# Moving the fp16 high-half copies off GpSimd: attention probabilities to VectorE in phase A, expert activations to ScalarE in phase B

A Trainium2 kernel in raw Bass, reviewed for correctness before it was run.

## The reference

~~~python
import numpy as np
import jax
import jax.numpy as jnp
def _softmax(x, axis=-1):
    return jax.nn.softmax(x, axis=axis)
def _gelu(x):
    return jax.nn.gelu(x, approximate=True)
def _silu(x):
    return jax.nn.silu(x)
def _sigmoid(x):
    return jax.nn.sigmoid(x)
def _layernorm(x, axis=-1, eps=1e-05):
    m = jnp.mean(x, axis=axis, keepdims=True)
    v = jnp.var(x, axis=axis, keepdims=True)
    return (x - m) / jnp.sqrt(v + eps)
def _scatter_add(tgt, idx, src, axis=0):
    return tgt.at[idx].add(src)
def _segment_sum(src, seg, n):
    return jax.ops.segment_sum(src, seg, n)
kernel_name = 'mk_vit_tower_d1_tok_img768_r4_f0a727'
def setup_inputs(seed: int=0):
    np.random.seed(seed)
    _w = jnp.asarray
    def _rec_inputs():
        import jax
        import jax.numpy as jnp
        _rk = jax.random.key(seed)
        x = -0.000356955 + 1 * jax.random.normal(jax.random.fold_in(_rk, 1), (64, 3, 224, 224), jnp.float32)
        return x
    x = _rec_inputs()
    def _L0_tok_setup():
        import jax, jax.numpy as jnp
        import numpy as np
        C, H, W = (3, 224, 224)
        P = 14
        PS = H // P
        PATCH_DIM = C * PS * PS
        HIDDEN = 192
        def patchify(images):
            n = images.shape[0]
            x = images.reshape(n, C, P, PS, P, PS)
            x = x.transpose(0, 2, 4, 1, 3, 5)
            return x.reshape(n, P * P, PATCH_DIM)
        key = jax.random.key(seed)
        k1, k2, k3 = jax.random.split(key, 3)
        images = jax.random.normal(k1, (128, C, H, W), dtype=jnp.float32)
        bound = 1.0 / np.sqrt(PATCH_DIM)
        W_lin = jax.random.uniform(k2, (HIDDEN, PATCH_DIM), minval=-bound, maxval=bound, dtype=jnp.float32)
        b_lin = jax.random.uniform(k3, (HIDDEN,), minval=-bound, maxval=bound, dtype=jnp.float32)
        cls_token = jnp.ones((1, HIDDEN), dtype=jnp.float32)
        return {'images': images, 'W_lin': W_lin, 'b_lin': b_lin, 'cls_token': cls_token}
    _L0_tok_all = _L0_tok_setup()
    _L0_tok_in = {k: v for k, v in _L0_tok_all.items() if k in ('W_lin', 'b_lin', 'cls_token')}
    del _L0_tok_all
    def _L0_attn_setup():
        import jax, jax.numpy as jnp
        import numpy as np
        B, N, C = (8, 256, 192)
        H = 12
        D = C // H
        SCALE = D ** (-0.5)
        EPS = 1e-05
        def _layer_norm(x):
            mean = x.mean(-1, keepdims=True)
            var = ((x - mean) ** 2).mean(-1, keepdims=True)
            return (x - mean) / jnp.sqrt(var + EPS)
        key = jax.random.key(seed)
        k1, k2, k3 = jax.random.split(key, 3)
        x = jax.random.normal(k1, (B, N, C), dtype=jnp.float32)
        qkv_weight = jax.random.normal(k2, (3 * C, C), dtype=jnp.float32) * C ** (-0.5)
        proj_weight = jax.random.normal(k3, (C, C), dtype=jnp.float32) * C ** (-0.5)
        return {'x': x, 'qkv_weight': qkv_weight, 'proj_weight': proj_weight}
    _L0_attn_all = _L0_attn_setup()
    _L0_attn_in = {k: v for k, v in _L0_attn_all.items() if k in ('qkv_weight', 'proj_weight')}
    del _L0_attn_all
    def _L0_ffn_setup():
        import jax, jax.numpy as jnp
        import numpy as np
        from jax import lax
        DIM = 192
        INTER = 128
        E = 8
        G = 4
        TOPK_G = 2
        TOPK = 2
        ROUTE_SCALE = 1.0
        def _gate(x2, gate_weight, gate_bias):
            T = x2.shape[0]
            scores = jax.nn.sigmoid(x2 @ gate_weight.T)
            s = scores + gate_bias
            sv = s.reshape(T, G, E // G)
            top2, _ = lax.top_k(sv, 2)
            group_scores = top2.sum(-1)
            _, gidx = lax.top_k(group_scores, TOPK_G)
            gmask = jnp.zeros((T, G), bool).at[jnp.arange(T)[:, None], gidx].set(True)
            masked = jnp.where(gmask[:, :, None], sv, -jnp.inf).reshape(T, E)
            _, idx = lax.top_k(masked, TOPK)
            w = jnp.take_along_axis(scores, idx, axis=1)
            w = w / (w.sum(-1, keepdims=True) + 1e-06) * ROUTE_SCALE
            return (w, idx)
        key = jax.random.key(seed)
        ks = jax.random.split(key, 9)
        s = 1.0 / np.sqrt(DIM)
        si = 1.0 / np.sqrt(INTER)
        return {'x': jax.random.normal(ks[0], (4, 1024, DIM), jnp.float32), 'gate_weight': jax.random.uniform(ks[1], (E, DIM), jnp.float32, -s, s), 'gate_bias': jnp.zeros((E,), jnp.float32), 'w1': jax.random.uniform(ks[2], (E, INTER, DIM), jnp.float32, -s, s), 'w2': jax.random.uniform(ks[3], (E, DIM, INTER), jnp.float32, -si, si), 'w3': jax.random.uniform(ks[4], (E, INTER, DIM), jnp.float32, -s, s), 'sw1': jax.random.uniform(ks[5], (INTER, DIM), jnp.float32, -s, s), 'sw2': jax.random.uniform(ks[6], (DIM, INTER), jnp.float32, -si, si), 'sw3': jax.random.uniform(ks[7], (INTER, DIM), jnp.float32, -s, s)}
    _L0_ffn_all = _L0_ffn_setup()
    _L0_ffn_in = {k: v for k, v in _L0_ffn_all.items() if k in ('gate_weight', 'gate_bias', 'w1', 'w2', 'w3', 'sw1', 'sw2', 'sw3')}
    del _L0_ffn_all
    return {'x': x, 'L0_tok_W_lin': _L0_tok_in['W_lin'], 'L0_tok_b_lin': _L0_tok_in['b_lin'], 'L0_tok_cls_token': _L0_tok_in['cls_token'], 'L0_attn_qkv_weight': _L0_attn_in['qkv_weight'], 'L0_attn_proj_weight': _L0_attn_in['proj_weight'], 'L0_ffn_gate_weight': _L0_ffn_in['gate_weight'], 'L0_ffn_gate_bias': _L0_ffn_in['gate_bias'], 'L0_ffn_w1': _L0_ffn_in['w1'], 'L0_ffn_w2': _L0_ffn_in['w2'], 'L0_ffn_w3': _L0_ffn_in['w3'], 'L0_ffn_sw1': _L0_ffn_in['sw1'], 'L0_ffn_sw2': _L0_ffn_in['sw2'], 'L0_ffn_sw3': _L0_ffn_in['sw3']}
def reference(x, L0_tok_W_lin, L0_tok_b_lin, L0_tok_cls_token, L0_attn_qkv_weight, L0_attn_proj_weight, L0_ffn_gate_weight, L0_ffn_gate_bias, L0_ffn_w1, L0_ffn_w2, L0_ffn_w3, L0_ffn_sw1, L0_ffn_sw2, L0_ffn_sw3):
    import jax
    import jax.numpy as jnp
    def _L0_tok_ref(images, W_lin, b_lin, cls_token):
        import jax, jax.numpy as jnp
        import numpy as np
        C, H, W = (3, 224, 224)
        P = 14
        PS = H // P
        PATCH_DIM = C * PS * PS
        HIDDEN = 192
        def patchify(images):
            n = images.shape[0]
            x = images.reshape(n, C, P, PS, P, PS)
            x = x.transpose(0, 2, 4, 1, 3, 5)
            return x.reshape(n, P * P, PATCH_DIM)
        patches = patchify(images)
        hidden = jnp.einsum('npd,hd->nph', patches, W_lin) + b_lin
        n = images.shape[0]
        cls = jnp.broadcast_to(cls_token[None], (n, 1, HIDDEN))
        return jnp.concatenate([cls, hidden], axis=1)
    def _L0_attn_ref(x, qkv_weight, proj_weight):
        import jax, jax.numpy as jnp
        import numpy as np
        B, N, C = (8, 256, 192)
        H = 12
        D = C // H
        SCALE = D ** (-0.5)
        EPS = 1e-05
        def _layer_norm(x):
            mean = x.mean(-1, keepdims=True)
            var = ((x - mean) ** 2).mean(-1, keepdims=True)
            return (x - mean) / jnp.sqrt(var + EPS)
        Bx, Nx, Cx = x.shape
        qkv = x @ qkv_weight.T
        qkv = qkv.reshape(Bx, Nx, 3, H, D).transpose(2, 0, 3, 1, 4)
        q, k, v = (qkv[0], qkv[1], qkv[2])
        q = _layer_norm(q) * SCALE
        k = _layer_norm(k)
        attn = jnp.einsum('bhnd,bhmd->bhnm', q, k)
        attn = jax.nn.softmax(attn, axis=-1)
        out = jnp.einsum('bhnm,bhmd->bhnd', attn, v)
        out = out.transpose(0, 2, 1, 3).reshape(Bx, Nx, Cx)
        return out @ proj_weight.T
    def _L0_ffn_ref(x, gate_weight, gate_bias, w1, w2, w3, sw1, sw2, sw3):
        import jax, jax.numpy as jnp
        import numpy as np
        from jax import lax
        DIM = 192
        INTER = 128
        E = 8
        G = 4
        TOPK_G = 2
        TOPK = 2
        ROUTE_SCALE = 1.0
        def _gate(x2, gate_weight, gate_bias):
            T = x2.shape[0]
            scores = jax.nn.sigmoid(x2 @ gate_weight.T)
            s = scores + gate_bias
            sv = s.reshape(T, G, E // G)
            top2, _ = lax.top_k(sv, 2)
            group_scores = top2.sum(-1)
            _, gidx = lax.top_k(group_scores, TOPK_G)
            gmask = jnp.zeros((T, G), bool).at[jnp.arange(T)[:, None], gidx].set(True)
            masked = jnp.where(gmask[:, :, None], sv, -jnp.inf).reshape(T, E)
            _, idx = lax.top_k(masked, TOPK)
            w = jnp.take_along_axis(scores, idx, axis=1)
            w = w / (w.sum(-1, keepdims=True) + 1e-06) * ROUTE_SCALE
            return (w, idx)
        B, S, D = x.shape
        x2 = x.reshape(-1, D)
        T = x2.shape[0]
        weights, indices = _gate(x2, gate_weight, gate_bias)
        cw = jnp.zeros((T, E), x.dtype).at[jnp.arange(T)[:, None], indices].add(weights)
        h1 = jnp.einsum('td,eid->tei', x2, w1)
        h3 = jnp.einsum('td,eid->tei', x2, w3)
        h = jax.nn.silu(h1) * h3
        y = jnp.einsum('tei,edi,te->td', h, w2, cw)
        z = jax.nn.silu(x2 @ sw1.T) * (x2 @ sw3.T) @ sw2.T
        return (y + z).reshape(B, S, D)
    h = _L0_tok_ref(x, L0_tok_W_lin, L0_tok_b_lin, L0_tok_cls_token)
    h = h + _L0_attn_ref(_layernorm(h, axis=-1), L0_attn_qkv_weight, L0_attn_proj_weight)
    h = h + _L0_ffn_ref(_layernorm(h, axis=-1), L0_ffn_gate_weight, L0_ffn_gate_bias, L0_ffn_w1, L0_ffn_w2, L0_ffn_w3, L0_ffn_sw1, L0_ffn_sw2, L0_ffn_sw3)
    return h
_drawn_inputs = setup_inputs
def setup_inputs(seed=0):
    import zlib
    import numpy as np
    out = dict(_drawn_inputs(seed))
    spreads = {'L0_tok_cls_token': (1.0, 0.2), 'L0_ffn_gate_bias': (0.0, 0.1)}
    factors = {}
    for name, (base, spread) in spreads.items():
        noise = np.random.default_rng([zlib.crc32(name.encode()), seed]).standard_normal(out[name].shape)
        drawn = base * np.exp(spread * noise) if base else spread * noise
        out[name] = jnp.asarray(drawn.astype(out[name].dtype))
    for name, factor in factors.items():
        out[name] = (out[name] * factor).astype(out[name].dtype)
    return out
~~~

## The kernel before

This version passed the check below.

Parts that the change does not touch are left out, as marked.

~~~python
from contextlib import ExitStack
import concourse.bass as bass
from concourse import mybir
F32 = mybir.dt.float32
F16 = mybir.dt.float16
ACT = mybir.ActivationFunctionType
ALU = mybir.AluOpType
AX = mybir.AxisListType
IMAGES = 64
CHANNELS, SIDE, GRID = 3, 224, 14
PS = SIDE // GRID
PATCHES = GRID * GRID
TOKENS = PATCHES + 1
PCHUNKS = CHANNELS * PS * PS // 128
TR = 99
SLOTS = 2 * TR
KEYS = (TR - 1, TR)
C = 192
KC = C // 2
HEADS, D = 12, 16
PAIRS = HEADS // 2
GROUPS = 2 * PAIRS
QB = 64
TRIO = 3
TRIOS = HEADS // TRIO
TB = TRIO * (2 * D + 1)
EXPERTS, INTER = 8, 128
NE = EXPERTS + 1
EGROUPS = 4
TOTAL = IMAGES * TOKENS
LANES = 4
GT = 128 * LANES
FULL = TOTAL // GT
REST = (TOTAL - FULL * GT) // LANES
SX = 64.0
SW = 256.0
SS = SX * SW
SV = 16.0
SQ = 16.0
SA = 64.0
EPS = 1e-5
UNROLL = 4
def wait(eng, sem, value):
    if isinstance(value, int) and value <= 0:
        return
    eng.wait_ge(sem, value)
def settle(eng, settled):
    eng.sem_inc(settled, 1)
class Index:
    def __init__(self, i, c, unroll=UNROLL, limit=IMAGES):
        self.i, self.c, self.unroll, self.limit = i, c, unroll, limit
    def back(self, d):
        return Index(self.i, self.c - d, self.unroll, self.limit)
    @property
# ... lines 55 to 64 left out
def vit_layer(nc, xp, w_lin, bias_cls, w_qkv, w_proj, w_gate, gate_bias, w13, w2,
              ident, before4, before8, out):
    hidden_dram = nc.dram_tensor("hidden_dram", [IMAGES, TOKENS, C], F32).ap()
    with ExitStack() as ctx:
        def sb(name, shape, dt=F32):
            return ctx.enter_context(nc.sbuf_tensor(name, shape, dt))
        def sem(name):
            return ctx.enter_context(nc.semaphore(name))
        with ExitStack():
# ... lines 74 to 139 left out
            with nc.Block() as block:
# ... lines 141 to 148 left out
                def _(act):
                    for n, (f, hi, _, _) in enumerate(weights):
                        act.wait_ge(w_loaded[n], 16)
                        if n == 1:
                            act.wait_ge(w_centred, 3)
                        act.activation(hi[:], f[:], ACT.Copy, scale=SW).then_inc(w_hi_done, 1)
                    act.wait_ge(consts_loaded, 16 * len(others))
                    act.activation(id16[:], id32[:], ACT.Copy).then_inc(consts_set, 1)
                @block.vector
                def _(dve):
# ... lines 159 to 193 left out
def phase_a(nc, xp, hidden_dram, sem, bufs):
    (lin_hi, lin_lo, qkv_hi, qkv_lo, proj_hi, proj_lo, id32, id16, biascls, minus_half, xin, x_hi, x_lo,
     h, stats, meanvar, h_rstd, h_vareps, xnorm, xT_hi, xT_lo, qk_sq, qk_var, qk_vareps, qk_rstd,
     qk_norm, qk_split, qT, kT, v_f, v, prob, prob_hi, prob_lo, oT, o_sum, o_rden, o_norm, onT_hi, onT_lo, h2) = (
        bufs[n] for n in (
            "lin_hi lin_lo qkv_hi qkv_lo proj_hi proj_lo id32 id16 biascls minus_half xin x_hi x_lo "
            "h stats meanvar h_rstd h_vareps xnorm xT_hi xT_lo qk_sq qk_var qk_vareps qk_rstd "
            "qk_norm qk_split qT kT v_f v prob prob_hi prob_lo oT o_sum o_rden o_norm onT_hi onT_lo h2").split())
    with ExitStack() as ctx:
        def ps(name, shape, dt=F32):
            return ctx.enter_context(nc.psum_tensor(name, shape, dt))
# ... lines 205 to 213 left out
        qk_ps = ps_qk[0:TR, 0:2 * C].rearrange("p (h d) -> p h d", d=D)
        TRP = TR + 1
        qkT_ps = ps_qkT[:, 0:PAIRS * TRP].rearrange("p (b s) -> p b s", s=TRP)
        sc = [b[:, 0:2 * SLOTS].rearrange("p (h s) -> p h s", h=2) for b in ps_sc]
        oT_ps = [b[0:TB, 0:2 * SLOTS].rearrange("p (g s) -> p g s", g=2) for b in ps_o]
        x_in = [sem(f"x_in{p}") for p in range(2)]
        h2_out = [sem(f"h2_out{p}") for p in range(2)]
        hid_done, xT_done, qk_done, v_done = sem("hid_done"), sem("xT_done"), sem("qk_done"), sem("v_done")
        qkT_done, sc_done, av_done = sem("qkT_done"), sem("sc_done"), sem("av_done")
        otok_done, onT_done, proj_done = sem("otok_done"), sem("onT_done"), sem("proj_done")
        xhi_done, xThi_done, sq_done, exp_done = sem("xhi_done"), sem("xThi_done"), sem("sq_done"), sem("exp_done")
        qkT_out, vf_done, oT_out, onThi_done = sem("qkT_out"), sem("vf_done"), sem("oT_out"), sem("onThi_done")
        xlo_done, h_done, stats_done, mv_done = sem("xlo_done"), sem("h_done"), sem("stats_done"), sem("mv_done")
        xnorm_done, xTlo_done, qkvar_done, qknorm_done = (
            sem("xnorm_done"), sem("xTlo_done"), sem("qkvar_done"), sem("qknorm_done"))
        plo_done = sem("plo_done")
        o_read, rden_done, onorm_done, onTlo_done, h2_done = (
            sem("o_read"), sem("rden_done"), sem("onorm_done"), sem("onTlo_done"), sem("h2_done"))
        hve_done, hrstd_done, qkve_done, qkrstd_done = (
            sem("hve_done"), sem("hrstd_done"), sem("qkve_done"), sem("qkrstd_done"))
        qksplit_done, phi_done, qkhi_done = sem("qksplit_done"), sem("phi_done"), sem("qkhi_done")
        vhi_done, vsplit_done = sem("vhi_done"), sem("vsplit_done")
        def run(fori, step):
            first = 2
            for k in range(first * UNROLL):
                step(Index(0, k))
            with fori(first, IMAGES // UNROLL) as i:
                for c in range(UNROLL):
                    step(Index(i, c))
            for k in range(IMAGES, IMAGES + 4):
                step(Index(0, k))
        block = ctx.enter_context(nc.Block())
        @block.sync
        def _(sp):
            def load(n):
                p = n.mod(2)
# ... lines 250 to 259 left out
            def step(k):
                if k.active():
                    load(k)
                if k.back(5).active():
                    store(k.back(5))
            run(sp.Fori, step)
            store(Index(0, IMAGES - 1))
# ... lines 267 to 269 left out
        def _(pe):
# ... lines 271 to 298 left out
            def qk(n, t):
# ... lines 300 to 302 left out
                wait(pe, qknorm_done, n.times(2, t))
                from_xT(ps_qk[0:TR, 0:2 * C], t, slice(0, 2 * C)).then_inc(qk_done, 1)
            def values(n, embedded):
                if embedded.active():
# ... lines 307 to 310 left out
            def transpose_qk(n, t, w):
                if w == 0:
                    wait(pe, qksplit_done, n.times(2, t + 1))
                wait(pe, qkT_out, n.times(4, 2 * t + w))
                part = qk_split[t][:, w * HEADS:(w + 1) * HEADS, :].rearrange("p (b h) e -> p b (h e)", h=2)
# ... lines 316 to 318 left out
            def scores(n, j):
                p, pair, m = n.mod(2), j // 2, j % 2
                if j == 0:
                    wait(pe, qkT_out, n.times(4, 4))
                wait(pe, exp_done, n.times(GROUPS, j - 1))
                for hh in range(2):
                    last = pe.matmul(sc[j % 2][0:KEYS[m], hh, :], kT[p][hh][:, pair, m * TR:m * TR + KEYS[m]],
                                     qT[p][:, pair, :], start=True, stop=True)
                last.then_inc(sc_done, 1)
            def attend(n, pair):
# ... lines 329 to 331 left out
                for hh in range(2):
# ... lines 333 to 335 left out
                    if hh == 0:
                        wait(pe, plo_done, n.times(GROUPS, 2 * pair + 2))
                    dst = oT_ps[trio // 2][:, trio % 2, :]
                    for m in range(2):
# ... lines 340 to 342 left out
                        last = pe.matmul(dst, own, prob_lo[r][rows, hh, :], start=False,
                                         stop=(place == TRIO - 1 and m == 1))
                last.then_inc(av_done, 1)
            def o_by_token(n, t):
                if t == 0:
# ... lines 348 to 362 left out
            def step(k):
                n1, n2, n3, n4 = (k.back(d) for d in (1, 2, 3, 4))
                for slot in range(PAIRS):
# ... lines 366 to 381 left out
                    if slot == 1 and n4.active():
                        if n2.active():
                            wait(pe, xThi_done, n2.times(1, 1))
                            wait(pe, xTlo_done, n2.times(1, 1))
                        o_by_token(n4, 0)
                    if slot == 2 and n4.active():
                        o_by_token(n4, 1)
                    if slot == 3 and n4.active():
                        wait(pe, onorm_done, n4.times(1, 1))
                        transpose_tokens(o_norm, onT_done)
                    if slot == 4 and n2.active():
# ... lines 393 to 395 left out
                    if slot == 5 and n1.active():
                        if n4.active():
                            wait(pe, h2_done, n4.times(1, 1))
                        elif n2.active():
                            wait(pe, xThi_done, n2.times(1, 1))
                            wait(pe, xTlo_done, n2.times(1, 1))
                        wait(pe, xnorm_done, n1.times(1, 1))
                        transpose_tokens(xnorm, xT_done)
            run(pe.Fori, step)
        @block.scalar
        def _(act):
            def split_x(n):
                p = n.mod(2)
                wait(act, x_in[p], n.halves(16, 16))
                wait(act, hid_done, n.times(1, -1))
                act.activation(x_hi[p][:], xin[p][:], ACT.Copy, scale=SX).then_inc(xhi_done, 1)
            def xT_out(n):
                wait(act, xT_done, n.times(1, 1))
                wait(act, v_done, n.times(1))
                act.activation(xT_hi[:], feat, ACT.Copy, scale=SX).then_inc(xThi_done, 1)
            def square(n, t):
                wait(act, qk_done, n.times(2, t + 1))
                wait(act, qkvar_done, n.times(2, t))
                act.activation(qk_sq[:], qk_ps, ACT.Square, scale=1.0 / SS).then_inc(sq_done, 1)
            def qkT_copy(n, t, w):
                wait(act, qkT_done, n.times(4, 2 * t + w + 1))
                if t == 0:
                    wait(act, sc_done, n.times(GROUPS, -GROUPS))
                cols = slice(t * TR, (t + 1) * TR)
                if w == 0:
                    act.activation(qT[n.mod(2)][:, :, cols], qkT_ps[:, :, 0:TR], ACT.Copy).then_inc(qkT_out, 1)
                else:
                    for hh in range(2):
# ... lines 429 to 436 left out
            def oT_copy(n, b):
                wait(act, av_done, n.times(PAIRS, 3 * b + 3))
                wait(act, otok_done, n.times(2))
                act.activation(oT[:, 2 * b:2 * b + 2, :], oT_ps[b], ACT.Copy).then_inc(oT_out, 1)
            def exponent(n, j):
                rows = slice(0, KEYS[j % 2])
                wait(act, sc_done, n.times(GROUPS, j + 1))
                wait(act, plo_done, n.times(GROUPS, j - 3))
                act.activation(prob[j % 4][rows], sc[j % 2][rows], ACT.Exp,
                               scale=D ** -0.5 / (SQ * SQ)).then_inc(exp_done, 1)
            def onT_out(n):
                wait(act, onT_done, n.times(1, 1))
                wait(act, proj_done, n.times(1))
                act.activation(onT_hi[:], feat, ACT.Copy, scale=SX).then_inc(onThi_done, 1)
            def step(k):
                n1, n2, n3, n4 = (k.back(d) for d in (1, 2, 3, 4))
# ... lines 453 to 475 left out
        def _(dve):
# ... lines 477 to 482 left out
            def hidden(n):
# ... lines 484 to 491 left out
                wait(dve, stats_done, n.times(2, 2))
                settle(dve, settled)
                for t in range(2):
                    dve.bn_aggr(meanvar[:, t, :], stats[:, t, :]).then_inc(mv_done, 1)
# ... lines 496 to 499 left out
                    last = dve.tensor_scalar(xnorm[:, t, :], h[n.mod(4)][:, t, :], meanvar[:, t, 0:1],
                                             h_rstd[:, t:t + 1], ALU.subtract, ALU.mult)
                last.then_inc(xnorm_done, 1)
            def xT_out(n):
                wait(dve, xThi_done, n.times(1, 1))
                dve.scalar_tensor_tensor(out=xT_lo[:], in0=feat, scalar=SX, in1=xT_hi[:],
                                         op0=ALU.mult, op1=ALU.subtract).then_inc(xTlo_done, 1)
            def qk_variance(n, t):
                wait(dve, sq_done, n.times(2, t + 1))
                dve.tensor_reduce(qk_var[:], qk_sq[:], AX.X, ALU.add).then_inc(qkvar_done, 1)
            def qk_normalise(n, t):
                wait(dve, qkrstd_done, n.times(2, t + 1))
                wait(dve, qksplit_done, n.times(2, t - 1))
                dve.tensor_tensor(qk_norm[t][:], qk_ps, qk_rstd[:].unsqueeze(2).broadcast_to([TR, 2 * HEADS, D]),
                                  ALU.mult).then_inc(qknorm_done, 1)
            def prob_rest(n, j):
                rows, r = slice(0, KEYS[j % 2]), j % 4
                wait(dve, phi_done, n.times(GROUPS, j + 1))
                dve.tensor_tensor(prob_lo[r][rows], prob[r][rows], prob_hi[r][rows],
                                  ALU.subtract).then_inc(plo_done, 1)
            def o_out(n, t):
                wait(dve, otok_done, n.times(2, t + 1))
                trios = ps_tr[0:TR, 0:TRIOS * TB].rearrange("p (g e) -> p g e", e=TB)
                dve.reciprocal(o_rden[:, t, :].rearrange("p (g i) -> p g i", i=TRIO),
                               trios[:, :, TRIO * 2 * D:TB]).then_inc(rden_done, 1)
                parts = trios[:, :, 0:TRIO * 2 * D].rearrange("p g (i two d) -> p g i d two", two=2, d=D)
                dve.tensor_reduce(o_sum[:, t, :, :].rearrange("p (g i) d -> p g i d", i=TRIO), parts,
                                  AX.X, ALU.add).then_inc(o_read, 1)
            def o_normalise(n):
                wait(dve, rden_done, n.times(2, 2))
                wait(dve, o_read, n.times(2, 2))
# ... lines 531 to 533 left out
                                  o_rden[:].rearrange("p t h -> p (t h)").unsqueeze(2)
                                  .broadcast_to([TR, 2 * HEADS, D]), ALU.mult).then_inc(onorm_done, 1)
            def onT_out(n):
                wait(dve, onThi_done, n.times(1, 1))
                dve.scalar_tensor_tensor(out=onT_lo[:], in0=feat, scalar=SX, in1=onT_hi[:],
                                         op0=ALU.mult, op1=ALU.subtract).then_inc(onTlo_done, 1)
            def residual(n):
                p = n.mod(2)
                wait(dve, proj_done, n.times(1, 1))
                wait(dve, h2_out[p], n.halves(32))
                dve.scalar_tensor_tensor(out=h2[p][:], in0=tok, scalar=1.0 / SS, in1=h[n.mod(4)][:],
                                         op0=ALU.mult, op1=ALU.add).then_inc(h2_done, 1)
            def step(k):
                n1, n2, n3, n4 = (k.back(d) for d in (1, 2, 3, 4))
                for slot in range(PAIRS):
                    for j in range(2):
                        if slot == 0 and n4.active():
                            prob_rest(n4, GROUPS - 2 + j)
                        if slot > 0 and n3.active():
                            prob_rest(n3, 2 * slot - 2 + j)
                    if n2.active():
                        if slot == 0:
                            qk_variance(n2, 0)
                            qk_normalise(n2, 0)
                        if slot == 1:
                            qk_variance(n2, 1)
                            qk_normalise(n2, 1)
                    if n4.active():
                        if slot == 1:
                            o_out(n4, 0)
                        if slot == 2:
                            o_out(n4, 1)
                            o_normalise(n4)
                        if slot == 4:
                            onT_out(n4)
                        if slot == 5:
                            residual(n4)
                    if n1.active():
                        if slot == 3:
                            hidden(n1)
                        if slot == 4:
                            norm_hidden(n1)
                        if slot == 5:
                            xT_out(n1)
                    if k.active() and slot == 5:
                        split_x(k)
            run(dve.Fori, step)
        @block.gpsimd
        def _(pool):
            settled = sem("pool_settled_a")
            def h_rstds(n):
                wait(pool, mv_done, n.times(2, 2))
# ... lines 586 to 597 left out
            def split_qk(n, t):
                wait(pool, qknorm_done, n.times(2, t + 1))
                wait(pool, qkT_done, n.times(4, 2 * t - 2))
                f, s = qk_norm[t], qk_split[t]
                q, k = slice(0, HEADS), slice(HEADS, 2 * HEADS)
                settle(pool, settled)
                pool.tensor_copy(s[:, :, 0:D], f[:]).then_inc(qkhi_done, 1)
                pool.tensor_copy(s[:, q, D:2 * D], f[:, q, :])
                pool.tensor_copy(s[:, k, 2 * D:3 * D], f[:, k, :])
                wait(pool, qkhi_done, n.times(2, t + 1))
                pool.tensor_tensor(s[:, q, 2 * D:3 * D], f[:, q, :], s[:, q, 0:D], ALU.subtract)
                pool.tensor_tensor(s[:, k, D:2 * D], f[:, k, :], s[:, k, 0:D],
                                   ALU.subtract).then_inc(qksplit_done, 1)
            def split_v(n):
                p = n.mod(2)
                wait(pool, vf_done, n.times(1, 1))
                wait(pool, av_done, n.times(PAIRS, -PAIRS))
                settle(pool, settled)
                own = [v_at(p, t, 0) for t in range(2)]
                rest = [v_at(p, t, D) for t in range(2)]
                for t in range(2):
                    f = v_f[:, t].rearrange("p (g i) d -> p g i d", i=TRIO)
                    pool.tensor_copy(own[t], f).then_inc(vhi_done, 1)
                wait(pool, vhi_done, n.times(2, 2))
                for t in range(2):
                    f = v_f[:, t].rearrange("p (g i) d -> p g i d", i=TRIO)
                    last = pool.tensor_tensor(rest[t], f, own[t], ALU.subtract)
                last.then_inc(vsplit_done, 1)
            def v_at(p, t, plus):
                tile = v[p][:, t, :, :]
                return bass.AP(tensor=tile.tensor, offset=tile.offset + plus,
                               ap=[[tile.ap[0][0], TR], [TRIO * TB, TRIOS], [TB + 2 * D, TRIO], [1, D]])
            def prob_first(n, j):
                rows, r = slice(0, KEYS[j % 2]), j % 4
                wait(pool, exp_done, n.times(GROUPS, j + 1))
                wait(pool, av_done, n.times(PAIRS, j // 2 - 1))
                settle(pool, settled)
                pool.tensor_copy(prob_hi[r][rows], prob[r][rows]).then_inc(phi_done, 1)
            def step(k):
                n1, n2, n3 = (k.back(d) for d in (1, 2, 3))
                for slot in range(PAIRS):
                    if n3.active():
                        prob_first(n3, 2 * slot)
                        prob_first(n3, 2 * slot + 1)
                    if n2.active() and slot < 2:
                        qk_rstds(n2, slot)
                        split_qk(n2, slot)
                    if n1.active() and slot == 4:
                        h_rstds(n1)
                    if n2.active() and slot == 5:
                        split_v(n2)
            run(pool.Fori, step)
def phase_b(nc, hidden_dram, out, sem, sb, bufs):
    w13_hi, w13_lo, w2_hi, w2_lo, gate_hi, gate_lo, id32, gbias, bef4, bef8, minus_half = (
        bufs[n] for n in "w13_hi w13_lo w2_hi w2_lo gate_hi gate_lo id32 gbias bef4 bef8 minus_half".split())
    with ExitStack() as ctx:
        def ps(name, shape, dt=F32):
            return ctx.enter_context(nc.psum_tensor(name, shape, dt))
        T, E, G = LANES, EXPERTS, EGROUPS
# ... lines 657 to 664 left out
        act1 = [sb(f"act1{p}", [INTER, GT]) for p in range(2)]
        inner = [sb(f"inner{p}", [INTER, GT]) for p in range(2)]
        in_hi = [sb(f"in_hi{p}", [INTER, GT], F16) for p in range(2)]
        in_lo = [sb(f"in_lo{p}", [INTER, GT], F16) for p in range(2)]
        half = sb("half", [128, T, E])
# ... lines 670 to 677 left out
        masked = sb("masked", [128, T, E])
        cmp8 = sb("cmp8", [128, T, E, E])
        eq8 = sb("eq8", [128, T, E, E])
        rank8 = sb("rank8", [128, T, E])
        wsel = sb("wsel", [128, T, E])
        den = sb("den", [128, T])
        rden = sb("rden", [128, T])
        comb = [sb(f"comb{p}", [128, T, E]) for p in range(2)]
        ps_h1 = [ps(f"ps_h1{b}", [128, 512]) for b in range(2)]
        ps_h3 = [ps(f"ps_h3{b}", [128, 512]) for b in range(2)]
        ps_y = [ps(f"ps_y{b}", [128, 512]) for b in range(2)]
        ps_x = [ps(f"ps_x{k}", [128, 512]) for k in range(2)]
        acc_in = [sem(f"acc_in{p}") for p in range(2)]
        acc_out = [sem(f"acc_out{p}") for p in range(2)]
        yT_done, gate_done, inner_done, y_done = sem("yT_done"), sem("gate_done"), sem("inner_done"), sem("y_done")
        yThi_done, tanh_done, silu_done = sem("yThi_done"), sem("tanh_done"), sem("silu_done")
        bst_done, bmv_done, bnorm_done, yTlo_done = (
            sem("bst_done"), sem("bmv_done"), sem("bnorm_done"), sem("yTlo_done"))
        route_step, route_done = sem("route_step"), sem("route_done")
        mul_done, inlo_done, acc_done = sem("mul_done"), sem("inlo_done"), sem("acc_done")
        bve_done, brstd_done, inhi_done = sem("bve_done"), sem("brstd_done"), sem("inhi_done")
        tokens_in = hidden_dram.rearrange("n t c -> (n t) c")
        tokens_out = out.rearrange("n t c -> (n t) c")
        LAST = FULL
        GROUPS_B = FULL + 1
        def rows_of(g):
            return REST if g.known and g.i * 2 + g.c == LAST else 128
        def full(dram):
            return dram[0:FULL * GT].rearrange("(g p t) c -> g p t c", p=128, t=T)
        def part(dram, g):
            if rows_of(g) == 128:
                return full(dram)[g.times(1)]
            return dram[FULL * GT:TOTAL].rearrange("(p t) c -> p t c", t=T)
        def run(fori, body):
            def at(i, c):
                return Index(i, c, 2, GROUPS_B)
# ... lines 714 to 721 left out
        def _(sp):
            def load(g):
                p = g.mod(2)
                wait(sp, acc_out[p], g.halves(16))
                sp.dma_start(acc[p][0:rows_of(g)], part(tokens_in, g)).then_inc(acc_in[p], 16)
            def store(g):
                p = g.mod(2)
                wait(sp, acc_done, g.times(2 * NE, 2 * NE))
                sp.dma_start(part(tokens_out, g), acc[p][0:rows_of(g)]).then_inc(acc_out[p], 16)
            load(Index(0, 0, 2, GROUPS_B))
            def body(g):
# ... lines 733 to 739 left out
        def _(pe):
            def transposes(g):
                R = rows_of(g)
                wait(pe, bnorm_done, g.times(1, 1))
                wait(pe, tanh_done, g.times(1))
                for k in range(2):
                    for t in range(T):
# ... lines 747 to 749 left out
            def gate(g):
                R, p = rows_of(g), g.mod(2)
                wait(pe, yThi_done, g.times(2, 2))
                wait(pe, yTlo_done, g.times(2, 2))
                for t in range(T):
# ... lines 755 to 761 left out
            def inner_products(g, e):
                N, p, b = T * rows_of(g), g.mod(2), (g.c + e) % 2
                if e == 0:
                    wait(pe, yThi_done, g.times(2, 2))
                    wait(pe, yTlo_done, g.times(2, 2))
                wait(pe, mul_done, g.times(NE, e - 1))
                for w, bank in ((0, ps_h1[b]), (1, ps_h3[b])):
                    for k in range(2):
# ... lines 770 to 775 left out
            def outer_products(g, e):
                R, b = rows_of(g), (g.c + e) % 2
                wait(pe, inlo_done, g.times(NE, e + 1))
                for half_no in range(2):
                    wait(pe, acc_done, g.times(2 * NE, 2 * e + half_no - 1))
                    for u in range(2):
                        t = 2 * half_no + u
# ... lines 783 to 786 left out
                        last = pe.matmul(dst, in_lo[b][:, s], w2_hi[:, e, :], start=False, stop=True)
                    last.then_inc(y_done, 1)
            first = Index(0, 0, 2, GROUPS_B)
            transposes(first)
            gate(first)
            def body(g):
                following = g.back(-1)
                for e in range(NE):
                    inner_products(g, e)
                    if e > 0:
                        outer_products(g, e - 1)
                    elif g.back(1).active():
                        outer_products(g.back(1), NE - 1)
                    if e == 4 and following.active():
                        transposes(following)
                    if e == 6 and following.active():
                        gate(following)
                if not following.active():
                    outer_products(g, NE - 1)
            run(pe.Fori, body)
        @block.scalar
        def _(act):
            def yT_out(g):
                N, p = T * rows_of(g), g.mod(2)
                wait(act, yT_done, g.times(1, 1))
                for k in range(2):
                    act.activation(yT_hi[p][:, k, 0:N], ps_x[k][0:KC, 0:N], ACT.Copy,
                                   scale=SX).then_inc(yThi_done, 1)
            def gate_out(g):
                R = rows_of(g)
                wait(act, gate_done, g.times(1, 1))
                act.activation(half[0:R], ps_x[0][0:R, 0:T * E].rearrange("p (t e) -> p t e", e=E), ACT.Tanh,
                               scale=0.5 / SS).then_inc(tanh_done, 1)
            def silu(g, e):
                N, b = T * rows_of(g), (g.c + e) % 2
                wait(act, inner_done, g.times(NE, e + 1))
                wait(act, mul_done, g.times(NE, e - 1))
                act.activation(act1[b][:, 0:N], ps_h1[b][:, 0:N], ACT.Silu, scale=1.0 / SS).then_inc(silu_done, 1)
            first = Index(0, 0, 2, GROUPS_B)
            yT_out(first)
            gate_out(first)
            def body(g):
                following = g.back(-1)
                for e in range(NE):
                    silu(g, e)
                    if e == 5 and following.active():
                        yT_out(following)
                    if e == 7 and following.active():
                        gate_out(following)
            run(act.Fori, body)
        @block.vector
        def _(dve):
            settled = sem("dve_settled_b")
            def stats_of(g):
                R, p = rows_of(g), g.mod(2)
                wait(dve, acc_in[p], g.halves(16, 16))
                for t in range(T):
                    dve.bn_stats(bstats[0:R, t, :], acc[p][0:R, t, :]).then_inc(bst_done, 1)
                wait(dve, bst_done, g.times(T, T))
                settle(dve, settled)
                for t in range(T):
                    dve.bn_aggr(bmv[0:R, t, :], bstats[0:R, t, :]).then_inc(bmv_done, 1)
            def normalise(g):
                R, p = rows_of(g), g.mod(2)
                wait(dve, brstd_done, g.times(1, 1))
                wait(dve, yT_done, g.times(1))
                for t in range(T):
# ... lines 854 to 856 left out
            def yT_out(g):
                N, p = T * rows_of(g), g.mod(2)
                for k in range(2):
                    wait(dve, yThi_done, g.times(2, k + 1))
                    dve.scalar_tensor_tensor(out=yT_lo[p][:, k, 0:N], in0=ps_x[k][0:KC, 0:N], scalar=SX,
                                             in1=yT_hi[p][:, k, 0:N], op0=ALU.mult,
                                             op1=ALU.subtract).then_inc(yTlo_done, 1)
            def route(g):
                R, p = rows_of(g), g.mod(2)
                r = slice(0, R)
                wait(dve, tanh_done, g.times(1, 1))
                n = [0]
                def then(ins):
# ... lines 870 to 908 left out
            ROUTE_STEPS = 19
            def multiply(g, e):
                N, b = T * rows_of(g), (g.c + e) % 2
                wait(dve, silu_done, g.times(NE, e + 1))
                wait(dve, inhi_done, g.times(NE, e - 1))
                dve.scalar_tensor_tensor(out=inner[b][:, 0:N], in0=ps_h3[b][:, 0:N], scalar=SA / SS,
                                         in1=act1[b][:, 0:N], op0=ALU.mult, op1=ALU.mult).then_inc(mul_done, 1)
            def inner_rest(g, e):
                N, b = T * rows_of(g), (g.c + e) % 2
                wait(dve, inhi_done, g.times(NE, e + 1))
                dve.tensor_tensor(in_lo[b][:, 0:N], inner[b][:, 0:N], in_hi[b][:, 0:N],
                                  ALU.subtract).then_inc(inlo_done, 1)
            def accumulate(g, e):
                R, p = rows_of(g), g.mod(2)
                if e == 0:
                    wait(dve, route_done, g.times(1, 1))
                wait(dve, acc_done, g.times(2 * NE, 2 * e))
                for half_no in range(2):
                    wait(dve, y_done, g.times(2 * NE, 2 * e + half_no + 1))
                    if e < EXPERTS:
                        for u in range(2):
# ... lines 930 to 945 left out
            def body(g):
                following = g.back(-1)
                for e in range(NE):
                    multiply(g, e)
                    inner_rest(g, e)
                    if e > 0:
                        accumulate(g, e - 1)
                    elif g.back(1).active():
                        accumulate(g.back(1), NE - 1)
                    if following.active():
                        if e == 2:
# ... lines 957 to 961 left out
                        if e == 7:
                            route(following)
                if not following.active():
                    accumulate(g, NE - 1)
            run(dve.Fori, body)
        @block.gpsimd
        def _(pool):
            settled = sem("pool_settled_b")
            def rstds(g):
                R = rows_of(g)
                wait(pool, bmv_done, g.times(T, T))
                settle(pool, settled)
                pool.tensor_scalar(bvareps[0:R], bmv[0:R, :, 1], EPS, None, ALU.add).then_inc(bve_done, 1)
                wait(pool, bve_done, g.times(1, 1))
                pool.tensor_tensor(brstd[0:R], bvareps[0:R], minus_half[0:R, 0:T], ALU.pow).then_inc(brstd_done, 1)
            def inner_first(g, e):
                N, b = T * rows_of(g), (g.c + e) % 2
                wait(pool, mul_done, g.times(NE, e + 1))
                wait(pool, y_done, g.times(2 * NE, 2 * e - 2))
                settle(pool, settled)
                pool.tensor_copy(in_hi[b][:, 0:N], inner[b][:, 0:N]).then_inc(inhi_done, 1)
            first = Index(0, 0, 2, GROUPS_B)
            rstds(first)
            def body(g):
                for e in range(NE):
                    inner_first(g, e)
                    if e == 2 and g.back(-1).active():
                        rstds(g.back(-1))
            run(pool.Fori, body)
def kernel(x, L0_tok_W_lin, L0_tok_b_lin, L0_tok_cls_token, L0_attn_qkv_weight, L0_attn_proj_weight,
           L0_ffn_gate_weight, L0_ffn_gate_bias, L0_ffn_w1, L0_ffn_w2, L0_ffn_w3, L0_ffn_sw1, L0_ffn_sw2,
           L0_ffn_sw3):
    import numpy as np
    import concourse.bacc as bacc
    from concourse.bass_utils import run_bass_kernel_spmd
    pixels = np.asarray(x).reshape(IMAGES, CHANNELS, GRID, PS, GRID, PS).transpose(0, 1, 3, 5, 2, 4)
    pixels = pixels.reshape(IMAGES, PCHUNKS, 128, PATCHES).transpose(0, 2, 1, 3)
    xp = np.zeros((IMAGES, 128, PCHUNKS, SLOTS), np.float32)
    xp[..., 0:TR] = pixels[..., 0:TR]
    xp[..., TR:SLOTS - 1] = pixels[..., TR - 1:PATCHES]
    def chunked(w, rows):
        w = np.asarray(w).T
        return np.ascontiguousarray(w.reshape(w.shape[0] // rows, rows, w.shape[1]).transpose(1, 0, 2))
    bias_cls = np.empty((TR, 2, C), np.float32)
    bias_cls[:] = np.asarray(L0_tok_b_lin)
# ... lines 1007 to 1009 left out
    w2 = np.concatenate([np.asarray(L0_ffn_w2), np.asarray(L0_ffn_sw2)[None]])
    w13 = np.stack([w1, w3], 1).reshape(NE, 2, INTER, 2, KC).transpose(4, 3, 0, 1, 2)
    gate_bias = np.empty((128, LANES, EXPERTS), np.float32)
    gate_bias[:] = np.asarray(L0_ffn_gate_bias)
# ... lines 1014 to 1023 left out
    ins = [nc.dram_tensor(n, a.shape, F32, kind="ExternalInput").ap() for n, a in arrays.items()]
    out = nc.dram_tensor("out", (IMAGES, TOKENS, C), F32, kind="ExternalOutput").ap()
# ... lines 1026 to 1029 left out
~~~

## The change

Both phases split fp32 operands into an fp16 high half and an fp16 remainder before the matmuls, and GpSimd used to write both high halves. The change has VectorE copy `prob` into `prob_hi` just ahead of `prob_rest`, two groups at a time. ScalarE copies `inner` into `in_hi` right after each expert's `silu`. GpSimd keeps the reciprocal square roots and the q/k and v splits, so the slow engine leaves the critical path while the semaphores keep their meaning.

~~~diff
--- before.py
+++ after.py
@@ -225,14 +225,14 @@
         qkT_out, vf_done, oT_out, onThi_done = sem("qkT_out"), sem("vf_done"), sem("oT_out"), sem("onThi_done")
         xlo_done, h_done, stats_done, mv_done = sem("xlo_done"), sem("h_done"), sem("stats_done"), sem("mv_done")
         xnorm_done, xTlo_done, qkvar_done, qknorm_done = (
             sem("xnorm_done"), sem("xTlo_done"), sem("qkvar_done"), sem("qknorm_done"))
-        plo_done = sem("plo_done")
+        phi_done, plo_done = sem("phi_done"), sem("plo_done")
         o_read, rden_done, onorm_done, onTlo_done, h2_done = (
             sem("o_read"), sem("rden_done"), sem("onorm_done"), sem("onTlo_done"), sem("h2_done"))
         hve_done, hrstd_done, qkve_done, qkrstd_done = (
             sem("hve_done"), sem("hrstd_done"), sem("qkve_done"), sem("qkrstd_done"))
-        qksplit_done, phi_done, qkhi_done = sem("qksplit_done"), sem("phi_done"), sem("qkhi_done")
+        qksplit_done, qkhi_done = sem("qksplit_done"), sem("qkhi_done")
         vhi_done, vsplit_done = sem("vhi_done"), sem("vsplit_done")
         def run(fori, step):
             first = 2
             for k in range(first * UNROLL):
@@ -511,8 +511,13 @@
                 wait(dve, qkrstd_done, n.times(2, t + 1))
                 wait(dve, qksplit_done, n.times(2, t - 1))
                 dve.tensor_tensor(qk_norm[t][:], qk_ps, qk_rstd[:].unsqueeze(2).broadcast_to([TR, 2 * HEADS, D]),
                                   ALU.mult).then_inc(qknorm_done, 1)
+            def prob_first(n, j):
+                rows, r = slice(0, KEYS[j % 2]), j % 4
+                wait(dve, exp_done, n.times(GROUPS, j + 1))
+                wait(dve, av_done, n.times(PAIRS, j // 2 - 1))
+                dve.tensor_copy(prob_hi[r][rows], prob[r][rows]).then_inc(phi_done, 1)
             def prob_rest(n, j):
                 rows, r = slice(0, KEYS[j % 2]), j % 4
                 wait(dve, phi_done, n.times(GROUPS, j + 1))
                 dve.tensor_tensor(prob_lo[r][rows], prob[r][rows], prob_hi[r][rows],
@@ -545,13 +550,14 @@
                                          op0=ALU.mult, op1=ALU.add).then_inc(h2_done, 1)
             def step(k):
                 n1, n2, n3, n4 = (k.back(d) for d in (1, 2, 3, 4))
                 for slot in range(PAIRS):
-                    for j in range(2):
-                        if slot == 0 and n4.active():
-                            prob_rest(n4, GROUPS - 2 + j)
-                        if slot > 0 and n3.active():
-                            prob_rest(n3, 2 * slot - 2 + j)
+                    for part in (prob_first, prob_rest):
+                        for j in range(2):
+                            if slot == 0 and n4.active():
+                                part(n4, GROUPS - 2 + j)
+                            if slot > 0 and n3.active():
+                                part(n3, 2 * slot - 2 + j)
                     if n2.active():
                         if slot == 0:
                             qk_variance(n2, 0)
                             qk_normalise(n2, 0)
@@ -626,20 +632,11 @@
             def v_at(p, t, plus):
                 tile = v[p][:, t, :, :]
                 return bass.AP(tensor=tile.tensor, offset=tile.offset + plus,
                                ap=[[tile.ap[0][0], TR], [TRIO * TB, TRIOS], [TB + 2 * D, TRIO], [1, D]])
-            def prob_first(n, j):
-                rows, r = slice(0, KEYS[j % 2]), j % 4
-                wait(pool, exp_done, n.times(GROUPS, j + 1))
-                wait(pool, av_done, n.times(PAIRS, j // 2 - 1))
-                settle(pool, settled)
-                pool.tensor_copy(prob_hi[r][rows], prob[r][rows]).then_inc(phi_done, 1)
             def step(k):
-                n1, n2, n3 = (k.back(d) for d in (1, 2, 3))
+                n1, n2 = (k.back(d) for d in (1, 2))
                 for slot in range(PAIRS):
-                    if n3.active():
-                        prob_first(n3, 2 * slot)
-                        prob_first(n3, 2 * slot + 1)
                     if n2.active() and slot < 2:
                         qk_rstds(n2, slot)
                         split_qk(n2, slot)
                     if n1.active() and slot == 4:
@@ -689,14 +686,15 @@
         ps_x = [ps(f"ps_x{k}", [128, 512]) for k in range(2)]
         acc_in = [sem(f"acc_in{p}") for p in range(2)]
         acc_out = [sem(f"acc_out{p}") for p in range(2)]
         yT_done, gate_done, inner_done, y_done = sem("yT_done"), sem("gate_done"), sem("inner_done"), sem("y_done")
-        yThi_done, tanh_done, silu_done = sem("yThi_done"), sem("tanh_done"), sem("silu_done")
+        yThi_done, tanh_done, silu_done, inhi_done = (
+            sem("yThi_done"), sem("tanh_done"), sem("silu_done"), sem("inhi_done"))
         bst_done, bmv_done, bnorm_done, yTlo_done = (
             sem("bst_done"), sem("bmv_done"), sem("bnorm_done"), sem("yTlo_done"))
         route_step, route_done = sem("route_step"), sem("route_done")
         mul_done, inlo_done, acc_done = sem("mul_done"), sem("inlo_done"), sem("acc_done")
-        bve_done, brstd_done, inhi_done = sem("bve_done"), sem("brstd_done"), sem("inhi_done")
+        bve_done, brstd_done = sem("bve_done"), sem("brstd_done")
         tokens_in = hidden_dram.rearrange("n t c -> (n t) c")
         tokens_out = out.rearrange("n t c -> (n t) c")
         LAST = FULL
         GROUPS_B = FULL + 1
@@ -821,15 +819,21 @@
                 N, b = T * rows_of(g), (g.c + e) % 2
                 wait(act, inner_done, g.times(NE, e + 1))
                 wait(act, mul_done, g.times(NE, e - 1))
                 act.activation(act1[b][:, 0:N], ps_h1[b][:, 0:N], ACT.Silu, scale=1.0 / SS).then_inc(silu_done, 1)
+            def inner_first(g, e):
+                N, b = T * rows_of(g), (g.c + e) % 2
+                wait(act, mul_done, g.times(NE, e + 1))
+                wait(act, y_done, g.times(2 * NE, 2 * e - 2))
+                act.activation(in_hi[b][:, 0:N], inner[b][:, 0:N], ACT.Copy).then_inc(inhi_done, 1)
             first = Index(0, 0, 2, GROUPS_B)
             yT_out(first)
             gate_out(first)
             def body(g):
                 following = g.back(-1)
                 for e in range(NE):
                     silu(g, e)
+                    inner_first(g, e)
                     if e == 5 and following.active():
                         yT_out(following)
                     if e == 7 and following.active():
                         gate_out(following)
@@ -973,21 +977,13 @@
                 settle(pool, settled)
                 pool.tensor_scalar(bvareps[0:R], bmv[0:R, :, 1], EPS, None, ALU.add).then_inc(bve_done, 1)
                 wait(pool, bve_done, g.times(1, 1))
                 pool.tensor_tensor(brstd[0:R], bvareps[0:R], minus_half[0:R, 0:T], ALU.pow).then_inc(brstd_done, 1)
-            def inner_first(g, e):
-                N, b = T * rows_of(g), (g.c + e) % 2
-                wait(pool, mul_done, g.times(NE, e + 1))
-                wait(pool, y_done, g.times(2 * NE, 2 * e - 2))
-                settle(pool, settled)
-                pool.tensor_copy(in_hi[b][:, 0:N], inner[b][:, 0:N]).then_inc(inhi_done, 1)
             first = Index(0, 0, 2, GROUPS_B)
             rstds(first)
             def body(g):
-                for e in range(NE):
-                    inner_first(g, e)
-                    if e == 2 and g.back(-1).active():
-                        rstds(g.back(-1))
+                if g.back(-1).active():
+                    rstds(g.back(-1))
             run(pool.Fori, body)
 def kernel(x, L0_tok_W_lin, L0_tok_b_lin, L0_tok_cls_token, L0_attn_qkv_weight, L0_attn_proj_weight,
            L0_ffn_gate_weight, L0_ffn_gate_bias, L0_ffn_w1, L0_ffn_w2, L0_ffn_w3, L0_ffn_sw1, L0_ffn_sw2,
            L0_ffn_sw3):
~~~

## The check

The check is the build for the chip, then a run in the instruction-level simulator with its race detector on. The run must end, and the outputs must be finite and agree with the reference within bounds. The ways it can end:

A. it passes
B. a data race: two accesses to the same memory (SBUF, PSUM or DRAM) that nothing orders, a PSUM bank conflict among them
C. a semaphore race: a wait that different increments can meet, or an increment or clear that is not ordered with a wait and can change what the wait sees
D. deadlock or hang: instructions wait on each other for ever, whether the build finds the cycle, the simulator stops, or the run times out
E. NaN or inf turns up in an output or on the way
F. wrong values: finite, but they differ from the reference by more than the check allows
G. a read of memory that was never written or still holds another tile's data, or an access out of bounds
H. the build refuses the kernel: no space, an operand or instruction that the hardware rules do not allow, or a check of the builder such as low-precision accumulation
I. the chip stops the program with an error

## The review, before the run

**Phase A: `prob_hi`, four buffers, r = j % 4.** VectorE writes and PE's `attend` reads.
- Reuse: group j overwrites what pair j//2 − 2 read. `wait(dve, av_done, n.times(PAIRS, j // 2 - 1))` is exactly that pair's completion. Across images, j = 0 waits for 6n − 1, which is pair 4 of image n−1, the last user of r = 0.
- Read after write on one engine: `prob_rest` waits for `phi_done` at 12n + j + 1, so it does not lean on VectorE program order. Each `prob_rest` has its own wait.
- PE is covered by `plo_done` at 2·pair + 2, which follows both copies.
- `prob[r]`: `exponent` waits for `plo_done` at j − 3. That still covers both readers, because `prob_first(j)` precedes `prob_rest(j)`.
- `prob_lo[r]`: the `av_done` wait in `prob_first` now sits earlier on the same engine.

**Phase A counts.** Slot 0 does j = 10, 11 of n4, and slots 1 to 5 do j = 0..9 of n3. That makes twelve `phi_done` increments per image, in j order. The drain steps to k = 67 finish image 63.

**Phase A cycles.** `prob_rest` stays in its slot and already needed `exp_done` and `av_done` through GpSimd. The one new constraint is that `prob_rest(j0)` follows `prob_first(j1)`, so it waits for `exp(j1)`.
- `exp(j1)` needs `plo` of j1 − 4, which an earlier slot produced.
- Scores for j1 need `exp` of j1 − 2.
- The only waiters on `plo(j0)` are `exponent(j0+4)`, which comes later on ScalarE, and `attend` of this pair, which needs j1 too. No cycle.

**GpSimd after losing its pacing waits.** The remaining functions must stand alone.
- `split_v` waits for `av_done` at 6n − 6, and `split_qk` for `qkT_done` at 4n + 2t − 2.
- `qk_rstd` is rewritten only after `split_qk` of the previous t saw `qknorm_done`.
- `h_rstd` of image k−1 is written after `split_qk(k-2)`, which descends from `xnorm_done(k-2)`.
- In phase B, `bvareps` and `brstd` are rewritten after `bmv_done(g+1)`. VectorE raises that after `normalise(g)` waited for `brstd_done(g)`.

**Phase B buffers.**
- `in_hi[b]`: ScalarE waits for `y_done` at 18g + 2e − 2, both halves of outer product e−2. NE = 9 is odd, and (g−1, 7) shares its parity with (g, 0), so the rule holds across groups.
- `inner[b]`: `multiply` waits for `inhi_done` at e − 1, and `inner_first` for `mul_done` at e + 1.
- `in_lo[b]` inherits PE's release through `inhi_done`. PE sees `in_hi` through `inlo_done`.
- `rstds` still runs once for each of the 25 groups: one before the loop and 24 inside it.

**Phase B cycles: the least trusted place.** ScalarE now runs `silu(e)`, `inner_first(e)`, then possibly `yT_out` or `gate_out`. `inner_first(e)` needs `mul(e)`, hence all of VectorE's trip e−1.
- `inner_rest(e-1)` needs an earlier ScalarE copy. `accumulate(e-2)` needs an outer product issued before `inner_products(e)`.
- At e = 7, `route` waits for `gate_out`, which follows `inner_first(7)`. `mul(7)` precedes `route`, so this is fine.
- At e = 5, ScalarE's `yT_out` now waits for `mul(5)`. If VectorE's own `yT_out` stood at trip 4, the two would deadlock; at trip 5 or 6 they do not. That line is left out. Trip 5 or 6 is natural, with PE transposing at 4, ScalarE evacuating at 5 and the gate matmul at 6.

**`settle` omitted.** Other VectorE code waits without it, including on its own semaphore (`acc_done` in `accumulate`). ScalarE never uses it.

**Numerics and legality.** Both copies are fp32 to fp16 in SBUF, starting at partition 0. `ACT.Copy` at unit scale already makes `id16`. The remainder is taken against the rounded value, so the split stays consistent. PSUM users and bank releases are unchanged.

Chances: A 0.87, B 0.04, C 0.02, D 0.04, E 0.005, F 0.01, G 0.005, H 0.01, I 0.00.
Forecast: A.

## The result

The version passed the check.

## Which parts matter

Each of these was run through the same check:

- the change without its part at lines 693 to 698 (from `yThi_done, tanh_done, silu_done = sem("yThi_done"), sem("tanh_done"), `) of the kernel before: passed the check

## Why

**`prob` to `prob_hi` to `prob_lo`, now all on VectorE.** The copy raises `phi_done`, and `prob_rest` still waits for it: `wait(dve, phi_done, n.times(GROUPS, j + 1))`. For j = 10 of image 0 that value is 11, the count after the copy for j = 10. Program order is not relied on. The Trainium skill's page "VectorE: DVE Perf Modes" says that consecutive VectorE instructions do not make a read after write safe. Dropping the wait because both instructions now share an engine would leave that read with no semaphore to order it (not run).

**Reuse of `prob_hi[r]`.** There are four buffers, so pair p takes over what pair p − 2 used. `wait(dve, av_done, n.times(PAIRS, j // 2 - 1))` gives 6n + p − 1, the count at which pair p − 2 is complete. With one less, this wait by itself would let the copy overwrite halves that PE may still be reading (not run).

**Order inside a slot.** `for part in (prob_first, prob_rest):` puts both copies ahead of both subtractions. With the tuple reversed, `prob_rest` would stand first on VectorE and wait for `phi_done`, while the instruction that raises it would stand behind it on the same engine. That is a deadlock (not run).

**`in_hi[b]` and `inner[b]`.** `wait(act, y_done, g.times(2 * NE, 2 * e - 2))` is 18g + 2e − 2, which is both halves of outer product e − 2. NE is 9 and `g.c` flips from group to group, so expert 7 of one group and expert 0 of the next share b, and the count stays right across the boundary. The same wait covers `inner_rest(e-2)`, because that outer product waited for `inlo_done`. `multiply` may rewrite `inner[b]` only at `inhi_done` 9g + e − 1, after `inner_first(e-2)`.

**ScalarE order.** `silu(g, e)` stands before `inner_first(g, e)`. `inner_first` needs `mul_done` of e, and `multiply` needs `silu_done` of e. With the two calls exchanged, `inner_first` would wait on ScalarE for a multiply that waits for the `silu` behind it (not run).

**The VectorE evacuation of `yT`.** ScalarE's `yT_out` at e = 5 now stands behind `inner_first(5)`, so behind `multiply(5)`. A VectorE `yT_out` in trip 4 would stand ahead of `multiply(5)` and wait for `yThi_done`, closing a cycle. PE bounds the place from above: `gate` in trip 6 waits for `yTlo_done` and precedes `inner_products(7)`, which `multiply(7)` needs. The line is left out, but a run that ends excludes trip 4 and fits trip 5 or 6.

**GpSimd without its old pacing.** In phase B, `rstds(g+1)` rewrites `brstd` after `bmv_done` of g + 1.
- VectorE's work for the following group in `body(g)` comes after `multiply(g, 0)`.
- `multiply(g, 0)` waits through `silu_done`, `inner_done`, `yThi_done` and `yT_done` back to `bnorm_done` of g, so the old `brstd` has been read by then.
- There are 25 groups, with one call before the loop and 24 inside it.

In phase A, `split_qk` and `split_v` keep their own waits on `qkT_done` and `av_done`.

**The run with a part left out.** Without the part at lines 693 to 698 the check still passes. `inhi_done` is then declared in its old tuple, so where it is declared does not matter. That run says nothing about the moved copies.

**Not settled.** No run moved only one phase. `settle` stood before both GpSimd copies and is absent from the new ones. The pass shows that this check does not need it there, but not what it does for GpSimd. No time was shown. ScalarE's `silu` for one expert now queues behind the previous expert's multiply, and the effect of that on speed is open.

## On a chip

The pass gives no chip time, and nothing shown says that the simulator exercises the trn2 event-accel deadlock that the Trainium skill's page "VectorE: DVE Perf Modes" describes, where high-rate semaphore increments from one engine can deadlock another. This change moves more on-completion increments onto VectorE and ScalarE. Whether their rate is high enough to matter rests on nothing shown.

## The review in hindsight

The forecast was right. The deciding step was to check each moved wait as a count against the last reader, for example "`y_done` at 18g + 2e − 2, both halves of outer product e−2", and then to ask which new queue positions could close a cycle.

It put its least trust in VectorE's `yT_out`, whose trip is not printed. It named trip 4 as a placement that would hang and found trip 5 or 6 natural. The run agrees. The upper bound could have been stated more firmly, since `gate` in trip 6 waits for `yTlo_done`.

One argument was thinner than it needed to be. For `brstd` it said "VectorE raises that after `normalise(g)` waited for `brstd_done(g)`". As worded, that names when the read may start and leaves unsaid that it has finished. The finished read follows from `multiply(g, 0)`, whose waits lead back to `bnorm_done`.

## What to carry to other kernels

When an instruction moves to another engine, carry its waits over with the same counts, and check whether the old engine's own order supplied anything that now needs a wait. Keep the semaphore between it and its consumer even if both now share an engine, because VectorE order alone does not make a read after write safe. Then read the new queue from the top: for everything now behind the moved instruction, ask whether what that instruction waits for could need it. Also check the engine that lost the work, whose remaining instructions must be held by their own waits.
